# A change to a kernel

A Trainium2 kernel in raw Bass. Each change is traced through the code before it is run; then its result is given, and at the end why.

## The inputs

From the reference program:

~~~python
kernel_name = 'mk_seq_preln_d1_jaxref_r4_864439'
_drawn_inputs = setup_inputs
def setup_inputs(seed: int=0):
    np.random.seed(seed)
    _w = jnp.asarray
    def _L0_attn_setup():
        import jax, jax.numpy as jnp
        import numpy as np
        EPS = 1e-08
        def elu_feature_map(x):
            return jax.nn.elu(x) + 1.0
        key = jax.random.key(seed)
        ks = jax.random.split(key, 5)
        B, S, D = (2, 1024, 256)
        scale = 1.0 / np.sqrt(D).astype(np.float32)
        x = jax.random.normal(ks[0], (B, S, D), dtype=jnp.float32)
        Wq = jax.random.normal(ks[1], (D, D), dtype=jnp.float32) * scale
        Wk = jax.random.normal(ks[2], (D, D), dtype=jnp.float32) * scale
        Wv = jax.random.normal(ks[3], (D, D), dtype=jnp.float32) * scale
        Wo = jax.random.normal(ks[4], (D, D), dtype=jnp.float32) * scale
        return {'x': x, 'Wq': Wq, 'Wk': Wk, 'Wv': Wv, 'Wo': Wo}
    _L0_attn_in = _L0_attn_setup()
    def _L0_ffn_setup():
        import jax, jax.numpy as jnp
        import numpy as np
        E, H, I = (8, 256, 128)
        NG, TKG, TOPK = (4, 2, 4)
        SCALE = 2.5
        def _mlp(x, wg, wu, wd):
            return jax.nn.silu(x @ wg) * (x @ wu) @ wd
        key = jax.random.key(seed)
        ks = jax.random.split(key, 8)
        s = 0.02
        return {'hidden_states': jax.random.normal(ks[0], (32, 64, H), jnp.float32), 'gate_w': jax.random.normal(ks[1], (E, H), jnp.float32) * np.float32(np.sqrt(2.0 / H)), 'correction_bias': jnp.zeros((E,), jnp.float32), 'Wg': jax.random.normal(ks[2], (E, H, I), jnp.float32) * s, 'Wu': jax.random.normal(ks[3], (E, H, I), jnp.float32) * s, 'Wd': jax.random.normal(ks[4], (E, I, H), jnp.float32) * s, 'Wg_s': jax.random.normal(ks[5], (H, I), jnp.float32) * s, 'Wu_s': jax.random.normal(ks[6], (H, I), jnp.float32) * s, 'Wd_s': jax.random.normal(ks[7], (I, H), jnp.float32) * s}
    _L0_ffn_in = _L0_ffn_setup()
    _d = {'L0_attn_x': _L0_attn_in['x'], 'L0_attn_Wq': _L0_attn_in['Wq'], 'L0_attn_Wk': _L0_attn_in['Wk'], 'L0_attn_Wv': _L0_attn_in['Wv'], 'L0_attn_Wo': _L0_attn_in['Wo'], 'L0_ffn_gate_w': _L0_ffn_in['gate_w'], 'L0_ffn_correction_bias': _L0_ffn_in['correction_bias'], 'L0_ffn_Wg': _L0_ffn_in['Wg'], 'L0_ffn_Wu': _L0_ffn_in['Wu'], 'L0_ffn_Wd': _L0_ffn_in['Wd'], 'L0_ffn_Wg_s': _L0_ffn_in['Wg_s'], 'L0_ffn_Wu_s': _L0_ffn_in['Wu_s'], 'L0_ffn_Wd_s': _L0_ffn_in['Wd_s']}
    _x0 = _d['L0_attn_x']
    _d['L0_attn_x'] = jax.random.normal(jax.random.fold_in(jax.random.key(seed), 1), (16, 512, 256), dtype=_x0.dtype)
    del _x0
    return _d
def setup_inputs(seed=0):
    import zlib
    import numpy as np
    out = dict(_drawn_inputs(seed))
    spreads = {'L0_ffn_correction_bias': (0.0, 0.8)}
    factors = {'L0_attn_Wq': 4.311,
     'L0_ffn_gate_w': 4.889,
     'L0_ffn_Wg': 3.602,
     'L0_ffn_Wu': 3.56,
     'L0_ffn_Wd': 3.563,
     'L0_ffn_Wg_s': 4.876,
     'L0_ffn_Wu_s': 4.775,
     'L0_ffn_Wd_s': 4.799}
    for name, (base, spread) in spreads.items():
        noise = np.random.default_rng([zlib.crc32(name.encode()), seed]).standard_normal(out[name].shape)
        drawn = base * np.exp(spread * noise) if base else spread * noise
        out[name] = jnp.asarray(drawn.astype(out[name].dtype))
    for name, factor in factors.items():
        out[name] = (out[name] * factor).astype(out[name].dtype)
    return out
~~~

## The kernel

This version passes the check below. Parts that the changes do not touch are left out, as marked.

~~~python
import concourse.bass as bass
from concourse import mybir
from contextlib import ExitStack
import numpy as np
B, S, D = 16, 512, 256
H, DH = 16, 16
E, FF = 8, 128
GROUPS, TOP_GROUPS, TOP_K = 4, 2, 4
ROUTE_SCALE = 2.5
LN_EPS, ATT_EPS, ROUTE_EPS = 1e-5, 1e-8, 1e-20
P = 128
SUBS = S // P
RG = P // SUBS
KC = D // P
MH = P // DH
PAIRS = H // 2
PER_G = E // GROUPS
SLOTS = E + 1
HALF = SUBS // 2
ET, HR, CW, SM, XB = 3, 3, 4, 8, 2
BANKS = 6
WARM = 16
BEGIN, END = 3, B
STEP = {
# ... lines 25 to 28 left out
        k.0.0 q.0.0 k.1.0 up.2.2 down.6.3 up.1.2 q.1.0 down.7.3 down.8.3 scores.0.0 up.4.2 v.1.0 v.0.0
        gate.4.2 gate.5.2 state.0.0 gate.3.2 up.3.2
        """,
    "ACT": """
        split.5.3 split.3.3 split.4.3 gate.8.3 gate.7.3 wide.1.1 gate.6.3 ln1_apply.0.0 take.2.2 take.3.2
        split.8.3 split.7.3 split.6.3 route.0.2 take.0.0 take.1.0 gate.0.2 gate.1.2 at.1.1 gate.2.2 k.0.0
        k.1.0 q.0.0 at.0.1 q.1.0 q_split.0.0 split.0.2 v.1.0 split.2.2 v.0.0 split.1.2 gate.4.2 gate.3.2
        gate.5.2 q_split.1.0 wide.0.0
        """,
    "POOL": """
        split.2.3 weigh.3.3 weigh.4.3 weigh.5.3 rstd2.0.2 split.5.3 split.4.3 split.3.3 rstd1.0.0 weigh.6.3
        take.2.2 take.3.2 weigh.8.3 weigh.7.3 split.8.3 split.6.3 split.7.3 take.1.0 take.0.0 qk.0.0 qk.1.0
        split.0.2 weigh.2.2 weigh.1.2 split.1.2
        """,
    "DVE": """
        wo.0.2 wo.1.2 ln2_stats.0.2 mask.7.1 mask.5.1 ln2_apply.0.2 blocks.1.2 mask.6.1 mask.4.1 ln1_stats.0.0
        gate.6.3 gate.8.3 up.8.3 up.6.3 gate.7.3 state.1.1 blocks.0.0 up.7.3 mask.11.1 mask.8.1 mask.10.1
        mask.9.1 mask.12.1 mask.15.1 mask.14.1 mask.13.1 router.0.2 spread.0.1 route.0.2 gate.0.2 spread.1.1
        gate.1.2 mult.1.1 mult.0.1 rank0.0.2 rank1.0.2 k.0.0 up.0.2 gate.2.2 cum.0.0 q.0.0 up.2.2 k.1.0 up.1.2
        cum.1.0 blocks.2.0 q.1.0 result.0.3 mask.0.0 mask.2.0 at.0.1 mask.3.0 den.0.0 mask.1.0 den.1.0
        state.0.0 gate.4.2 at.1.1 gate.3.2 up.4.2 up.3.2 gate.5.2 up.5.2
        """,
    "SP": """
        load_x.0.0 put.1.2 get.1.2 put.0.0 get.0.0 cw_store.0.2 cw_load.1.2 cw_load.0.2 put.2.0 get.2.0
        cw_load.2.2 cw_load.3.2 store.0.3 cw_load.4.2 cw_load.6.2 cw_load.7.2 cw_load.5.2
        """,
}
FIRST = {
# ... lines 57 to 66 left out
    "ACT": """
        piece.0.0 piece.1.0 turn.1.0 turn.0.0 piece.2.0 v.1.0 piece.3.0 k.0.0 piece.4.0 piece.5.0 q.0.0 k.1.0
        q_split.0.0 q.1.0 mask.1.0 v.0.0 mask.3.0 k_turn.0.0 ln1_apply.0.1 mask.7.0 piece.6.0 turn.0.1
        turn.1.1 mask.5.0 q_split.1.0 k_turn.1.0 wide.0.0 mask.9.0 mask.11.0 mask.13.0 piece.7.0 mask.15.0
        k.0.1 q.0.1 wide.1.0 at.0.0 q_split.0.1 q.1.1 mask.1.1 mask.3.1 at.1.0 k.1.1 mask.5.1 mask.7.1
        q_split.1.1 k_turn.1.1 v.1.1 v.0.1 k_turn.0.1 mask.9.1 mask.11.1 piece.8.0 turn.3.0 turn.2.0 mask.13.1
        ln1_apply.0.2 gate.1.0 wide.0.1 mask.15.1 gate.2.0 turn.0.2 gate.0.0 piece.9.0 wide.1.1 route.0.0
        at.0.1 turn.1.2 k.0.2 q.0.2 split.0.0 q_split.0.2 k.1.2 at.1.1 v.1.2 k_turn.0.2 v.0.2 q.1.2 split.1.0
        gate.3.0 gate.4.0 split.2.0 k_turn.1.2 wide.0.2 gate.5.0 q_split.1.2
        """,
    "POOL": """
        rstd1.0.0 piece.1.0 piece.2.0 piece.3.0 piece.4.0 piece.5.0 rstd1.0.1 qk.0.0 mask.1.0 mask.3.0
        mask.7.0 mask.5.0 qk.1.0 mask.11.0 mask.13.0 mask.9.0 mask.15.0 piece.6.0 at.0.0 piece.7.0 at.1.0
        mask.1.1 qk.0.1 mask.3.1 mask.5.1 rstd2.0.0 mask.9.1 mask.7.1 rstd1.0.2 qk.1.1 piece.8.0 mask.13.1
        mask.11.1 mask.15.1 split.0.0 piece.9.0 weigh.1.0 qk.0.2 split.1.0 at.0.1 qk.1.2 weigh.2.0 at.1.1
        """,
    "DVE": """
        ln1_stats.0.0 ln1_apply.0.0 piece.0.0 turn.1.0 turn.0.0 ln1_stats.0.1 k.0.0 q.0.0 k.1.0 cum.0.0 q.1.0
        mask.2.0 mask.0.0 mask.4.0 mask.6.0 den.0.0 turn.1.1 turn.0.1 state.0.0 cum.1.0 mask.10.0 mask.8.0
        den.1.0 mask.14.0 spread.0.0 mask.12.0 k.0.1 mult.0.0 q.0.1 state.1.0 spread.1.0 mult.1.0 mask.2.1
        q.1.1 mask.0.1 cum.0.1 wo.0.0 k.1.1 wo.1.0 mask.4.1 ln2_stats.0.0 ln1_stats.0.2 state.0.1
        ln2_apply.0.0 mask.6.1 mask.8.1 mask.10.1 turn.3.0 turn.2.0 state.1.1 cum.1.1 mask.14.1 mask.12.1
        den.0.1 den.1.1 gate.1.0 spread.0.1 turn.0.2 router.0.0 mult.0.1 gate.2.0 gate.0.0 turn.1.2 route.0.0
        rank0.0.0 up.0.0 spread.1.1 rank1.0.0 q.0.2 k.0.2 mult.1.1 cum.0.2 up.1.0 k.1.2 cum.1.2 q.1.2 mask.2.2
        mask.3.2 up.2.0 mask.0.2 mask.1.2 den.0.2 gate.4.0 gate.3.0 den.1.2 state.0.2 gate.5.0 up.5.0 up.3.0
        up.4.0
        """,
    "SP": """
        load_x.0.0 consts.0.0 piece.0.0 piece.1.0 piece.2.0 load_x.0.1 piece.3.0 piece.4.0 piece.5.0 piece.6.0
        piece.7.0 load_x.0.2 piece.8.0 piece.9.0 cw_store.0.0 cw_load.3.0 cw_load.0.0 cw_load.2.0 cw_load.1.0
        cw_load.5.0 cw_load.4.0 cw_load.7.0 cw_load.6.0
        """,
}
LAST = {
# ... lines 101 to 122 left out
        weigh.2.14 rstd2.0.15 split.1.14 split.2.14 weigh.3.14 split.3.14 weigh.4.14 weigh.5.14 split.4.14
        split.5.14 take.2.15 weigh.6.14 take.3.15 split.6.14 weigh.8.14 weigh.7.14 split.7.14 split.8.14
        weigh.0.15 weigh.1.15 split.0.15 weigh.2.15 split.1.15 weigh.3.15 split.2.15 split.3.15 weigh.4.15
        weigh.5.15 split.4.15 split.5.15 split.6.15
        """,
    "DVE": """
        wo.0.14 wo.1.14 ln2_stats.0.14 mask.7.15 mask.4.15 mask.5.15 ln2_apply.0.14 gate.6.13 blocks.1.14
        mask.6.15 up.6.13 state.1.15 gate.8.13 up.8.13 gate.7.13 up.7.13 mask.8.15 mask.9.15 mask.11.15
        mask.10.15 mask.12.15 mask.13.15 mask.15.15 spread.1.15 router.0.14 spread.0.15 gate.0.14 mask.14.15
        route.0.14 rank0.0.14 rank1.0.14 up.0.14 result.0.13 mult.1.15 mult.0.15 gate.2.14 at.1.15 gate.1.14
        gate.3.14 at.0.15 up.1.14 up.2.14 wo.1.15 wo.0.15 ln2_stats.0.15 up.3.14 ln2_apply.0.15 blocks.1.15
        gate.4.14 gate.5.14 up.4.14 up.5.14 gate.6.14 up.6.14 gate.8.14 gate.7.14 up.8.14 up.7.14 router.0.15
        route.0.15 rank0.0.15 rank1.0.15 gate.1.15 gate.2.15 gate.0.15 up.0.15 up.2.15 up.1.15 result.0.14
# ... lines 136 to 145 left out
BANK = {
# ... lines 147 to 155 left out
BANKED = ("turn", "v", "k", "q", "k_turn", "state", "scores", "o", "wo", "router", "gate", "up")
def entries(text):
    return [(name, int(i), int(n)) for name, i, n in (entry.split(".") for entry in text.split())]
def program(engine):
    step = entries(STEP[engine])
    middle = [(name, i, t - lag) for t in range(BEGIN, END) for name, i, lag in step if 0 <= t - lag < B]
    return entries(FIRST[engine]) + middle + entries(LAST[engine])
def slot_weights(i, b):
    return (i + 1) % SLOTS if b == B - 1 else i
def fills(name, i):
    if name == "scores":
        return [("scores", 4 * i + g) for g in range(4)]
    if name == "values":
        return [("o", i // 2)] if i % 2 == 0 else []
    return [(name, i)] if name in BANKED else []
def nth(engine, names, per=1):
    count, table = 0, {}
    for name, i, b in program(engine):
        if name in names:
            count += per
            table[name, i, b] = count
    return table
def nth_of(engine, name, i, per=1):
    batches = [b for other, j, b in program(engine) if (other, j) == (name, i)]
    return {b: per * (n + 1) for n, b in enumerate(batches)}
def fill_counts():
    count, table = 0, {}
    for name, i, b in program("PE"):
        if name == "scores":
            for g in range(4):
                count += 1
                table["scores", 4 * i + g, b] = count
        elif name in BANKED or name in ("values", "inter"):
            count += 1
            table[name, i, b] = count
    return table
def bank_uses():
    count, table = [0] * BANKS, {}
    for name, i, b in program("PE"):
        for use in fills(name, i):
            count[BANK[use]] += 1
            table[use + (b,)] = count[BANK[use]]
    return table
FILLED, USES = fill_counts(), bank_uses()
TURNED = [{b for name, j, b in program("PE") if (name, j) == part} for part in (("turn", 0), ("turn", 2), ("k_turn", 0))]
def linear_attention_moe(nc, x, w_qkvo, w_gate_up, w_down, w_router, bias, consts, out):
    f32, f32r = mybir.dt.float32, mybir.dt.float32r
    ALU, ACT, AX = mybir.AluOpType, mybir.ActivationFunctionType, mybir.AxisListType
    ctx = ExitStack()
    with ctx:
        def sb(name, shape, dt=f32):
            return ctx.enter_context(nc.sbuf_tensor(name, shape, dt))
        def ps(name, shape):
            return ctx.enter_context(nc.psum_tensor(name, shape, f32))
        def sem(name):
            return ctx.enter_context(nc.semaphore(name))
        wa_hi, wa_lo = (sb(f"wa_{n}", [P, KC, 4 * D], f32r) for n in ("hi", "lo"))
        wg_hi, wg_lo = (sb(f"wg_{n}", [P, SLOTS, 2, KC, FF], f32r) for n in ("hi", "lo"))
        wd_hi, wd_lo = (sb(f"wd_{n}", [P, SLOTS, D], f32r) for n in ("hi", "lo"))
        wr = sb("wr", [P, KC, RG])
        bias_sb = sb("bias_sb", [P, E])
        cst = sb("cst", [P, CONST_COLS])
# ... lines 218 to 226 left out
        xa_hi, xa_lo = (sb(f"xa_{n}", [P, KC, S], f32r) for n in ("hi", "lo"))
        at_hi, at_lo = (sb(f"at_{n}", [P, KC, S], f32r) for n in ("hi", "lo"))
        num_t = sb("num_t", [P, KC, S])
        norm2 = num_t[:, :, :].rearrange("p k (a d) -> p (k a) d", d=D)
        xt_hi, xt_lo = ([sb(f"xt_{n}{i}", [P, KC, S], f32r) for i in range(2)] for n in ("hi", "lo"))
        kf, qf = sb("kf", [P, KC, S]), sb("qf", [P, KC, S])
        expo = sb("expo", [P, 2, S])
        norm1 = expo[:, :, :].rearrange("p k (a d) -> p (k a) d", d=D)
        landed = [t[:, :, :].rearrange("p h (a k n) -> p (h a) k n", k=KC, n=P) for t in (expo, num_t)]
        q_half = sb("q_half", [P, 2, S])
        blocks = sb("blocks", [P, SUBS * D])
        k_tok = sb("k_tok", [P, KC, SUBS - 1, P])
        v_win = sb("v_win", [P, SUBS, PAIRS, 3, DH])
        scores = sb("scores", [P, SM, 4, P])
        st = sb("st", [P, KC, SUBS - 1, P])
        cum = sb("cum", [P, KC, S])
        den = sb("den", [P, S // DH])
        rden = sb("rden", [P, KC, S // DH])
# ... lines 245 to 249 left out
        def compared(n):
            return compare[:, 0:SUBS * n, 0:2 * n].rearrange("p (s a) (t b) -> p s a t b", s=SUBS, t=2)
# ... lines 252 to 263 left out
        h_hi, h_lo = (sb(f"h_{n}", [P, HR, S], f32r) for n in ("hi", "lo"))
        bank = [ps(f"bank{i}", [P, S]) for i in range(BANKS)]
        y_bank = [ps(f"y_bank{i}", [P, 2, D]) for i in range(2)]
        cw_dram = nc.dram_tensor("cw_dram", [2, E, S], f32, kind="Internal").ap()
        x_dram = [nc.dram_tensor(f"x{i}_dram", [2, SUBS * D, P], f32, kind="Internal").ap() for i in (1, 2)]
        k_dram = nc.dram_tensor("k_dram", [2, KC * (SUBS - 1) * P, P], f32, kind="Internal").ap()
# ... lines 270 to 281 left out
        filled = sem("filled")
        drained = [sem(f"drained{i}") for i in range(BANKS)]
        down_done, half_done = sem("down_done"), sem("half_done")
        DOWN = nth("PE", ("down",))
# ... lines 286 to 292 left out
        h_lo_dve, H_LO_DVE = sem("h_lo_dve"), nth("DVE", ("split",))
        norm1_ready, NORM1 = sem("norm1_ready"), {("ln1_apply", 0, b): b + 1 for b in range(B)}
        turn_hi, TURN_HI = sem("turn_hi"), nth("ACT", ("turn",))
        relu_done, exp_done = sem("relu_done"), sem("exp_done")
        EXPO = nth("ACT", ("k", "q"))
        q_half_done, Q_HALF = sem("q_half_done"), nth("ACT", ("q_split",), 2)
        rden_wide, WIDE = sem("rden_wide"), nth("ACT", ("wide",))
        at_hi_done, AT_HI = sem("at_hi_done"), nth("ACT", ("at",))
        expn_done, EXPN = sem("expn_done"), nth("ACT", ("route",))
        tanh_done, TANH = sem("tanh_done"), nth("ACT", ("gate",))
        h_hi_done, H_HI = sem("h_hi_done"), nth("ACT", ("split",))
        var1_ready, VAR1 = sem("var1_ready"), nth("DVE", ("ln1_stats",), 2)
        var2_ready, VAR2 = sem("var2_ready"), nth("DVE", ("ln2_stats",))
# ... lines 306 to 320 left out
        GOT = [nth_of("SP", "get", i, 16) for i in range(3)]
# ... lines 322 to 324 left out
        def wait_for(eng, s, value):
            if value > shown.get((id(eng), id(s)), 0):
                eng.wait_ge(s, value)
                shown[id(eng), id(s)] = value
        def wait(eng, s, table, name, i, b):
            if b >= 0:
                wait_for(eng, s, table[name, i, b])
        def wait_filled(eng, name, i, b):
            wait(eng, filled, FILLED, name, i, b)
        def wait_drained(eng, name, i, b):
            if b >= 0:
                wait_for(eng, drained[BANK[name, i]], USES[name, i, b])
        def wait_free(eng, use, b):
            n = USES[use + (b,)] - 1
            if n > 0:
                wait_for(eng, drained[BANK[use]], n)
        def wait_blocks(eng, i, b):
            n = BLOCKED["blocks", i, b] - 1
            if n > 0:
                wait_for(eng, put_done, 64 * n)
        def wait_weighed(eng, i, b):
            if ("weigh", i, b) in WEIGHED:
                wait_for(eng, weighed, WEIGHED["weigh", i, b])
            else:
                wait_for(eng, weighed_dve, WEIGHED_DVE["weigh", i, b])
        def wait_h_lo(eng, i, b):
            if ("split", i, b) in H_LO:
                wait_for(eng, h_lo_done, H_LO["split", i, b])
            else:
                wait_for(eng, h_lo_dve, H_LO_DVE["split", i, b])
        def cw_extra(k):
            return scores[:, k - CW, :, :].rearrange("p a q -> p (a q)")
        def cw_buffer(eng, i, b):
            k = slot_weights(i, b) - 1
            if b == B - 1 and k >= CW:
                wait_for(eng, cw_last[k - CW], 16)
                return cw_extra(k)
            n = E * b + k
            wait_for(eng, cw_loaded[n % CW], 16 * (n // CW + 1))
            return cw_all[:, n % CW, :]
        def wait_at(eng, i, b):
            if b < 0:
                return
            if ("at", i, b) in AT_LO:
                wait_for(eng, at_lo_done, AT_LO["at", i, b])
            else:
                wait_for(eng, at_lo_pool, AT_POOL["at", i, b])
        def wait_normal(eng, which, b):
            for i in (2 * which, 2 * which + 1):
                if b in TURNED[which]:
                    wait_drained(eng, "turn", i, b)
                else:
                    wait_for(eng, taken_lo, TAKEN_LO["take", i, b])
        def slot(b, e, n):
            return divmod(SLOTS * b + e - n, SLOTS)
        GU = 2 * KC * FF
# ... lines 381 to 383 left out
        PIECES = [(w_qkvo[:, kc], 4 * D, wa_hi[:, kc], wa_lo[:, kc]) for kc in range(KC)]
# ... lines 385 to 394 left out
        NP, NS = len(PIECES), len(staging)
        staged = [sem(f"staged{n}") for n in range(NP)]
        GATE_PIECE = [KC + i // 2 for i in range(SLOTS)]
        DOWN_PIECE = [KC + (SLOTS + 1) // 2 + i // 4 for i in range(SLOTS)]
        def wait_split(eng, n):
            if ("piece", n, 0) in SPLIT_DVE:
                wait_for(eng, attn_split, SPLIT_DVE["piece", n, 0])
            else:
                wait_for(eng, split_lo, SPLIT_POOL["piece", n, 0])
# ... lines 404 to 406 left out
            def load_x(b):
                wait_drained(sp, "wo", 0, b - XB)
                wait_drained(sp, "wo", 1, b - XB)
                if b == 0:
                    sp.dma_start(x_in[0][:, 0:HALF, :], x_v[0][:, 0:HALF, :]).then_inc(x_half, 16)
                    sp.dma_start(x_in[0][:, HALF:SUBS, :], x_v[0][:, HALF:SUBS, :]).then_inc(x_loaded[0], 16)
                else:
                    sp.dma_start(x_in[b % XB][:, :, :], x_v[b]).then_inc(x_loaded[b % XB], 16)
# ... lines 415 to 471 left out
        def _(act):
            def weights_high(n):
                _, cols, hi, _ = PIECES[n]
                act.wait_ge(staged[n], 16)
                nc.scalar.activation(hi, staging[n % NS][:, 0:cols], ACT.Copy).then_inc(split_hi, 1)
            act.wait_ge(zeros_set, 1)
            nc.scalar.activation(warm[:, :], power, ACT.Tanh)
            for name, i, b in program("ACT"):
# ... lines 480 to 502 left out
                elif name == "take":
# ... lines 504 to 513 left out
                    nc.scalar.activation(dst[:, i % 2, :].rearrange("p (s n) -> p s n", n=P),
                                         landed[i // 2][:, :, i % 2, :], ACT.Copy).then_inc(taken_hi, 1)
                elif name == "v":
                    if b == 0:
                        act.wait_ge(zeros_set, 2)
                    act.wait_ge(filled, FILLED["v", i, b])
                    for j in range(4):
                        wait_filled(act, "values", j, b - 1)
                    for j in range(2):
                        wait_filled(act, "state", j, b - 1)
                    nc.scalar.activation(v_win[:, 2 * i:2 * i + 2, :, 0:3:2, :]
                                         .rearrange("p s g t d -> p (s g) t d"),
                                         bank[BANK["v", i]][:, :].rearrange("p (g t d) -> p g t d", t=2, d=DH),
                                         ACT.Copy).then_inc(drained[BANK["v", i]], 1)
                elif name in ("k", "q"):
                    e = int(name == "q")
                    act.wait_ge(filled, FILLED[name, i, b])
                    wait_drained(act, name, 1 - i, b if i == 1 else b - 1)
                    nc.scalar.activation(expo[:, e, :], bank[BANK[name, i]][:, :], ACT.Relu, scale=-1.0)\
# ... lines 533 to 536 left out
                elif name == "q_split":
                    act.wait_ge(drained[BANK["q", i]], USES["q", i, b])
                    if b == 0:
                        act.wait_ge(small_in, 48)
                    wait_filled(act, "scores", 11 - 8 * i, b if i == 1 else b - 1)
                    wait_filled(act, "scores", 15 - 8 * i, b if i == 1 else b - 1)
                    for j in range(2):
                        nc.scalar.activation(q_half[:, j, :], qf[:, i, :], ACT.Copy,
                                             scale=cst[:, C_EO + j:C_EO + j + 1]).then_inc(q_half_done, 1)
                elif name == "k_turn":
                    act.wait_ge(filled, FILLED["k_turn", i, b])
                    wait_filled(act, "state", i, b - 1)
                    nc.scalar.activation(k_tok[:, i, :, :].rearrange("p c d -> p (c d)"),
                                         bank[BANK["k_turn", i]][:, 0:(SUBS - 1) * P], ACT.Copy)\
                        .then_inc(drained[BANK["k_turn", i]], 1)
                elif name == "mask":
                    if b == 0:
                        wait_split(act, KC + 3)
                    act.wait_ge(filled, FILLED["scores", i, b])
                    wait_filled(act, "values", (i // 4 - 2) % 4, b if i >= 8 else b - 1)
                    nc.scalar.activation(scores[:, i % SM, :, :].rearrange("p h q -> p (h q)"),
                                         bank[BANK["scores", i]][:, :], ACT.Copy)\
                        .then_inc(drained[BANK["scores", i]], 1)
                elif name == "wide":
                    act.wait_ge(rden_done, RDEN["den", i, b])
                    nc.scalar.activation(cum[:, i, :].rearrange("p (a d) -> p a d", d=DH),
                                         rden[:, i, :].unsqueeze(2).broadcast_to([P, S // DH, DH]),
                                         ACT.Copy).then_inc(rden_wide, 1)
                elif name == "at":
                    act.wait_ge(drained[BANK["o", i]], USES["o", i, b])
                    wait_filled(act, "wo", 0, b - 1)
                    wait_filled(act, "wo", 1, b - 1)
                    nc.scalar.activation(at_hi[:, i, :], num_t[:, i, :], ACT.Copy).then_inc(at_hi_done, 1)
                elif name == "route":
                    act.wait_ge(drained[BANK["router", 0]], USES["router", 0, b])
                    wait(act, cw_ready, CW_READY, "rank1", 0, b - 1)
                    nc.scalar.activation(sig[:, :, :], logit[:, :, 0:E], ACT.Exp, scale=-1.0)\
                        .then_inc(expn_done, 1)
                elif name == "gate":
                    act.wait_ge(filled, FILLED["gate", i, b])
                    before, e = slot(b, i, ET)
                    if before >= 0:
# ... lines 579 to 581 left out
                elif name == "split":
                    if slot_weights(i, b) == 0:
                        act.wait_ge(drained[BANK["up", i]], USES["up", i, b])
                    else:
                        wait_weighed(act, i, b)
                    before, e = slot(b, i, HR)
                    wait(act, down_done, DOWN, "down", e, before)
                    nc.scalar.activation(h_hi[:, i % HR, :], et[:, i % ET, :], ACT.Copy).then_inc(h_hi_done, 1)
        @block.gpsimd
        def _(pool):
            nc.gpsimd.memset(power, -0.5).then_inc(zeros_set, 1)
            nc.gpsimd.memset(v_win[:, :, :, 1, :], 0.0).then_inc(zeros_set, 1)
            nc.gpsimd.memset(cw[:, :, :], 0.0).then_inc(zeros_set, 1)
            pool.wait_ge(zeros_set, 1)
            for name, i, b in program("POOL"):
                if name == "piece":
                    pool.wait_ge(split_hi, i + 1)
                    _, cols, hi, lo = PIECES[i]
                    nc.gpsimd.tensor_tensor(lo, staging[i % NS][:, 0:cols], hi.bitcast(f32), ALU.subtract)\
                        .then_inc(split_lo, 1)
                elif name == "rstd1":
                    pool.wait_ge(var1_ready, VAR1["ln1_stats", 0, b])
                    wait(pool, norm1_ready, NORM1, "ln1_apply", 0, b - 1)
                    nc.gpsimd.tensor_tensor(rstd1[:, :], veps1[:, :], power, ALU.pow).then_inc(rstd1_ready, 1)
                    pool.wait_ge(rstd1_ready, b + 1)
                    nc.gpsimd.tensor_tensor(shift1[:, :], minus_mean[:, :], rstd1[:, :], ALU.mult)\
                        .then_inc(shift_ready, 1)
                elif name == "take":
                    pool.wait_ge(taken_hi, TAKEN_HI["take", i, b])
                    dst, hi = (xa_lo, xa_hi) if i < 2 else (xt_lo[b % 2], xt_hi[b % 2])
                    nc.gpsimd.tensor_tensor(dst[:, i % 2, :].rearrange("p (s n) -> p s n", n=P),
                                            landed[i // 2][:, :, i % 2, :],
                                            hi[:, i % 2, :].bitcast(f32).rearrange("p (s n) -> p s n", n=P),
                                            ALU.subtract).then_inc(taken_lo, 1)
                elif name == "rstd2":
                    pool.wait_ge(var2_ready, VAR2["ln2_stats", 0, b])
                    wait(pool, norm2_ready, NORM2, "ln2_apply", 0, b - 1)
                    nc.gpsimd.tensor_tensor(rstd2[:, :], veps2[:, :], power, ALU.pow).then_inc(rstd2_ready, 1)
                elif name == "qk":
                    pool.wait_ge(cum_done, CUM["cum", i, b])
                    pool.wait_ge(drained[BANK["q", i]], USES["q", i, b])
                    nc.gpsimd.tensor_tensor(cum[:, i, :], cum[:, i, :], qf[:, i, :], ALU.mult).then_inc(qk_done, 1)
                elif name == "mask":
                    pool.wait_ge(drained[BANK["scores", i]], USES["scores", i, b])
                    nc.gpsimd.tensor_tensor(scores[:, i % SM, :, :], scores[:, i % SM, :, :],
                                            causal.unsqueeze(1).broadcast_to([P, 4, P]), ALU.mult).then_inc(masked, 1)
                elif name == "at":
                    pool.wait_ge(at_hi_done, AT_HI["at", i, b])
                    nc.gpsimd.tensor_tensor(at_lo[:, i, :], num_t[:, i, :], at_hi[:, i, :].bitcast(f32), ALU.subtract)\
                        .then_inc(at_lo_pool, 1)
                elif name == "weigh":
                    weights = cw_buffer(pool, i, b)
                    pool.wait_ge(drained[BANK["up", i]], USES["up", i, b])
                    nc.gpsimd.tensor_tensor(et[:, i % ET, :], et[:, i % ET, :], weights, ALU.mult).then_inc(weighed, 1)
                elif name == "split":
                    pool.wait_ge(h_hi_done, H_HI["split", i, b])
                    nc.gpsimd.tensor_tensor(h_lo[:, i % HR, :], et[:, i % ET, :], h_hi[:, i % HR, :].bitcast(f32),
                                            ALU.subtract).then_inc(h_lo_done, 1)
        @block.vector
        def _(dve):
            pair = sig_c[:, :, :].rearrange("p s (g t) -> p s g t", t=PER_G)
            own = [0]
            def link(ins):
                own[0] += 1
                ins.then_inc(chain, 1)
                dve.wait_ge(chain, own[0])
            def layernorm_stats(src, mv, veps, ready, loaded=None, value=0):
                for s in range(SUBS):
                    if loaded is not None and s == HALF:
                        dve.wait_ge(loaded, value)
                    last = nc.vector.bn_stats(stats[:, s, :], src[:, s, :])
                link(last)
                for j in range(SUBS):
                    last = nc.vector.bn_aggr(mv[:, j, :], stats[:, j, :])
                link(last)
                nc.vector.tensor_scalar(veps[:, :], mv[:, :, 1], LN_EPS, None, ALU.add).then_inc(ready, 1)
            def beaten(values, n, cmp, before, rank):
                other = values.unsqueeze(2).broadcast_to([P, SUBS, n, n])
                own_v = values.unsqueeze(3).broadcast_to([P, SUBS, n, n])
                nc.vector.tensor_tensor(cmp[:, :, :, 0, :], other, own_v, ALU.is_gt)
                link(nc.vector.tensor_tensor(cmp[:, :, :, 1, :], other, own_v, ALU.is_equal))
                link(nc.vector.tensor_tensor(cmp[:, :, :, 1, :], cmp[:, :, :, 1, :],
                                             before.unsqueeze(1).broadcast_to([P, SUBS, n, n]), ALU.mult))
                link(nc.vector.tensor_reduce(rank[:, :, :], cmp[:, :, :, :, :].rearrange("p s a t b -> p (s a) (t b)"),
                                             AX.X, ALU.add))
            link(nc.vector.memset(compare[:, :, DH:DH + 1], ATT_EPS))
            for name, i, b in program("DVE"):
# ... lines 669 to 693 left out
                    nc.vector.tensor_tensor(dst[:, i % 2, :], bank[BANK["turn", i]][:, :],
                                            hi[:, i % 2, :].bitcast(f32), ALU.subtract)\
                        .then_inc(drained[BANK["turn", i]], 1)
                elif name in ("k", "q"):
                    dve.wait_ge(exp_done, EXPO[name, i, b])
                    if name == "k":
                        if b - 1 in TURNED[2]:
                            wait_filled(dve, "k_turn", i, b - 1)
                        else:
                            wait(dve, blocked, BLOCKED, "blocks", 2, b - 1)
                        wait_filled(dve, "scores", 8 * i + 3, b - 1)
                        wait_filled(dve, "scores", 8 * i + 7, b - 1)
                        wait(dve, cum_done, CUM, "cum", i, b - 1)
                    else:
                        wait(dve, q_half_done, Q_HALF, "q_split", i, b - 1)
                        wait_filled(dve, "inter", 2 * i, b - 1)
                        wait_filled(dve, "inter", 2 * i + 1, b - 1)
                        wait(dve, qk_done, QK, "qk", i, b - 1)
                    dst = kf if name == "k" else qf
                    nc.vector.scalar_tensor_tensor(dst[:, i, :], bank[BANK[name, i]][:, :], 0.0,
                                                   expo[:, int(name == "q"), :], ALU.max, ALU.add)\
                        .then_inc(drained[BANK[name, i]], 1)
                elif name == "blocks":
                    wait_blocks(dve, i, b)
                    if i == 0:
                        dve.wait_ge(norm1_ready, NORM1["ln1_apply", 0, b])
                        src = expo
                    elif i == 1:
                        dve.wait_ge(norm2_ready, NORM2["ln2_apply", 0, b])
                        src = num_t
                    else:
                        dve.wait_ge(drained[BANK["k", 0]], USES["k", 0, b])
                        dve.wait_ge(drained[BANK["k", 1]], USES["k", 1, b])
                        src = kf
                    n = (SUBS - 1) * P if i == 2 else S
# ... lines 729 to 731 left out
                elif name == "state":
                    dve.wait_ge(filled, FILLED["state", i, b])
                    wait_filled(dve, "inter", 2 * i, b - 1)
                    wait_filled(dve, "inter", 2 * i + 1, b - 1)
                    nc.vector.tensor_tensor(st[:, i, :, :],
# ... lines 737 to 739 left out
                        .then_inc(drained[BANK["state", i]], 1)
                    dve.wait_ge(drained[BANK["state", i]], USES["state", i, b])
                    nc.vector.tensor_tensor(st[:, i, 1, :], st[:, i, 0, :], st[:, i, 1, :], ALU.add)\
                        .then_inc(state_done, 1)
# ... lines 744 to 746 left out
                elif name == "cum":
                    dve.wait_ge(drained[BANK["k", i]], USES["k", i, b])
                    wait(dve, rden_spread, SPREAD, "spread", i, b - 1)
                    nc.vector.tensor_tensor_scan(cum[:, i, :], one.broadcast_to([P, S]), kf[:, i, :], 0.0,
                                                 ALU.mult, ALU.add).then_inc(cum_done, 1)
                elif name == "mask":
                    if b == 0:
# ... lines 754 to 877 left out
        def _(pe):
            def product(dst, lhs, rhs, first, last, shared=False):
                (lh, ll), (rh, rl) = lhs, rhs
                for n, (l, r) in enumerate(((lh, rh), (lh, rl), (ll, rh))):
                    ins = nc.tensor.matmul(dst, l, r, start=first and n == 0, stop=last and n == 2,
                                           skip_group_check=shared)
                return ins
            def cols(parts, *index):
                return tuple(p[index] for p in parts)
            WA, WG, WD = (wa_hi, wa_lo), (wg_hi, wg_lo), (wd_hi, wd_lo)
            XA, AT = (xa_hi, xa_lo), (at_hi, at_lo)
            ALL = slice(None)
            pe.wait_ge(small_in, 48)
            for n in range(WARM):
                nc.tensor.transpose(bank[BANK["turn", 0]][:, 0:P], ident, ident)
            for name, i, b in program("PE"):
                XT = (xt_hi[b % 2], xt_lo[b % 2])
# ... lines 895 to 932 left out
                elif name in ("v", "wo"):
# ... lines 934 to 938 left out
                    if b == 0:
                        for n in range(KC):
                            wait_split(pe, n)
                    src = XA if name == "v" else AT
                    w0 = 2 * D if name == "v" else 3 * D
                    for j in range(2):
                        s = 2 * i + j
                        for kc in range(KC):
                            last = product(bk[:, j * D:(j + 1) * D], cols(src, ALL, kc, slice(s * P, (s + 1) * P)),
                                           cols(WA, ALL, kc, slice(w0, w0 + D)), kc == 0, kc == KC - 1)
                    last.then_inc(filled, 1)
                elif name in ("k", "q"):
                    w0 = (D if name == "k" else 0) + i * P
                    wait_normal(pe, 0, b)
                    if b == 0:
                        for n in range(KC):
                            wait_split(pe, n)
                    for kc in range(KC):
                        last = product(bk[:, :], cols(WA, ALL, kc, slice(w0, w0 + P)),
                                       cols(XA, ALL, kc, ALL), kc == 0, kc == KC - 1)
                    last.then_inc(filled, 1)
                elif name == "k_turn":
                    pe.wait_ge(drained[BANK["k", i]], USES["k", i, b])
                    for c in range(SUBS - 1):
                        last = nc.tensor.transpose(bk[:, c * P:(c + 1) * P], kf[:, i, c * P:(c + 1) * P], ident)
                    last.then_inc(filled, 1)
                elif name == "state":
                    if b in TURNED[2]:
                        pe.wait_ge(drained[BANK["k_turn", i]], USES["k_turn", i, b])
                    else:
                        pe.wait_ge(got[2], GOT[2][b])
                    pe.wait_ge(drained[BANK["v", 0]], USES["v", 0, b])
                    pe.wait_ge(drained[BANK["v", 1]], USES["v", 1, b])
                    for c in range(SUBS - 1):
                        last = nc.tensor.matmul(bk[:, c * P:(c + 1) * P].rearrange("p (g t d) -> p g t d", t=2, d=DH),
                                                k_tok[:, i, c, :], v_win[:, c, i * 4:(i + 1) * 4, 0:3:2, :],
                                                start=True, stop=True)
                    last.then_inc(filled, 1)
                elif name == "scores":
                    m, c0 = i // 2, 2 * (i % 2)
                    pe.wait_ge(drained[BANK["k", m]], USES["k", m, b])
                    pe.wait_ge(q_half_done, Q_HALF["q_split", m, b])
                    for j in range(2):
                        cs = slice((c0 + j) * P, (c0 + j + 1) * P)
                        for g in range(4):
                            rows = slice(32 * g, 32 * g + 32)
                            last = nc.tensor.matmul(
                                bank[BANK["scores", 4 * i + g]][:, j * 2 * P:(j + 1) * 2 * P]
                                .rearrange("p (h q) -> p h q", h=2),
                                kf[rows, m, cs], q_half[rows, :, cs], start=True, stop=True)
                            if j == 1:
                                last.then_inc(filled, 1)
                elif name == "values":
                    m = i // 2
                    for g in range(4):
                        pe.wait_ge(drained[BANK["scores", 4 * i + g]], USES["scores", 4 * i + g, b])
                        if ("mask", 4 * i + g, b) in MASKED:
                            pe.wait_ge(masked, MASKED["mask", 4 * i + g, b])
                    pe.wait_ge(drained[BANK["v", i % 2]], USES["v", i % 2, b])
                    for c in (2 * (i % 2), 2 * (i % 2) + 1):
                        for h in range(2):
                            for g in range(4):
                                last = nc.tensor.matmul(
# ... lines 1002 to 1004 left out
                                    start=(c == 0 and h == 0), stop=False, skip_group_check=True)
                    last.then_inc(filled, 1)
                elif name == "inter":
                    m = i // 2
                    pe.wait_ge(drained[BANK["q", m]], USES["q", m, b])
                    for c in ((1,), (2, 3))[i % 2]:
                        if c == 1:
                            pe.wait_ge(drained[BANK["state", m]], USES["state", m, b])
                        else:
                            pe.wait_ge(state_done, 2 * STATE["state", m, b] - 3 + c)
                        last = nc.tensor.matmul(bank[BANK["o", m]][:, c * P:(c + 1) * P], st[:, m, c - 1, :],
                                                qf[:, m, c * P:(c + 1) * P], start=False, stop=True,
                                                skip_group_check=True)
                    last.then_inc(filled, 1)
                elif name == "router":
                    wait_normal(pe, 1, b)
                    whole = [t.bitcast(f32) for t in (XT[0][:, :, :], XT[1][:, :, :])] if b in TURNED[1] else [None]
                    for n, src in enumerate(whole):
# ... lines 1023 to 1030 left out
C_IDENT = 0
C_CAUSAL = C_IDENT + P
C_BLOCK = C_CAUSAL + P
C_EO = C_BLOCK + P
C_TIE_E = C_EO + 2
C_TIE_G = C_TIE_E + E * E
C_ONE = C_TIE_G + GROUPS * GROUPS
CONST_COLS = C_ONE + 1
def constants():
    c = np.zeros((P, CONST_COLS), np.float32)
    p = np.arange(P)
    c[:, C_IDENT:C_IDENT + P] = np.eye(P)
    c[:, C_CAUSAL:C_CAUSAL + P] = p[None, :] >= p[:, None]
    c[:, C_BLOCK:C_BLOCK + P] = (p[:, None] // DH) == (p[None, :] // DH)
    c[:, C_EO] = (p // DH) % 2 == 0
    c[:, C_EO + 1] = (p // DH) % 2 == 1
    for at, n in ((C_TIE_E, E), (C_TIE_G, GROUPS)):
        c[:, at:at + n * n] = (np.arange(n)[None, :] < np.arange(n)[:, None]).reshape(-1)
    c[:, C_ONE] = 1.0
    return c
def kernel(**inputs):
# ... lines 1052 to 1055 left out
    gate = np.concatenate([g["ffn_Wg_s"][None], g["ffn_Wg"]])
    up = np.concatenate([g["ffn_Wu_s"][None], g["ffn_Wu"]])
# ... lines 1058 to 1070 left out
    for name, v in arrays.items():
        v = np.ascontiguousarray(v)
        ins[f"in_{name}"] = v
        args.append(nc.dram_tensor(f"in_{name}", v.shape, mybir.dt.from_np(v.dtype), kind="ExternalInput").ap())
    args.append(nc.dram_tensor("out_y", (B, S, D), mybir.dt.float32, kind="ExternalOutput").ap())
# ... lines 1076 to 1079 left out
~~~

## The check

Each version is built for the chip and then run in the instruction-level simulator with its race detector on. The run must end, and the outputs must be finite and agree with the reference within bounds. A version can fail by a data race, a semaphore race, a deadlock, NaN or inf, wrong values, a read of memory that it has not written, or a refusal by the build. The simulator fills memory that was never written with NaN and refuses most reads of bytes that still belong to an earlier tile.

## Change 1, to the kernel above

~~~diff
--- before.py
+++ after.py
@@ -32,12 +32,12 @@
     "ACT": """
         split.5.3 split.3.3 split.4.3 gate.8.3 gate.7.3 wide.1.1 gate.6.3 ln1_apply.0.0 take.2.2 take.3.2
         split.8.3 split.7.3 split.6.3 route.0.2 take.0.0 take.1.0 gate.0.2 gate.1.2 at.1.1 gate.2.2 k.0.0
-        k.1.0 q.0.0 at.0.1 q.1.0 q_split.0.0 split.0.2 v.1.0 split.2.2 v.0.0 split.1.2 gate.4.2 gate.3.2
+        k.1.0 k_split.0.0 q.0.0 at.0.1 q.1.0 k_split.1.0 q_split.0.0 split.0.2 v.1.0 split.2.2 v.0.0 split.1.2 gate.4.2 gate.3.2
         gate.5.2 q_split.1.0 wide.0.0
         """,
     "POOL": """
         split.2.3 weigh.3.3 weigh.4.3 weigh.5.3 rstd2.0.2 split.5.3 split.4.3 split.3.3 rstd1.0.0 weigh.6.3
-        take.2.2 take.3.2 weigh.8.3 weigh.7.3 split.8.3 split.6.3 split.7.3 take.1.0 take.0.0 qk.0.0 qk.1.0
+        take.2.2 take.3.2 weigh.8.3 weigh.7.3 split.8.3 split.6.3 split.7.3 take.1.0 take.0.0 qk.0.0 k_split.0.0 qk.1.0 k_split.1.0
         split.0.2 weigh.2.2 weigh.1.2 split.1.2
         """,
     "DVE": """
@@ -45,7 +45,7 @@
         gate.6.3 gate.8.3 up.8.3 up.6.3 gate.7.3 state.1.1 blocks.0.0 up.7.3 mask.11.1 mask.8.1 mask.10.1
         mask.9.1 mask.12.1 mask.15.1 mask.14.1 mask.13.1 router.0.2 spread.0.1 route.0.2 gate.0.2 spread.1.1
         gate.1.2 mult.1.1 mult.0.1 rank0.0.2 rank1.0.2 k.0.0 up.0.2 gate.2.2 cum.0.0 q.0.0 up.2.2 k.1.0 up.1.2
-        cum.1.0 blocks.2.0 q.1.0 result.0.3 mask.0.0 mask.2.0 at.0.1 mask.3.0 den.0.0 mask.1.0 den.1.0
+        cum.1.0 blocks.2.0 q.1.0 q_split.0.0 result.0.3 mask.0.0 mask.2.0 at.0.1 mask.3.0 den.0.0 mask.1.0 den.1.0 q_split.1.0
         state.0.0 gate.4.2 at.1.1 gate.3.2 up.4.2 up.3.2 gate.5.2 up.5.2
         """,
     "SP": """
@@ -71,14 +71,14 @@
         k.0.1 q.0.1 wide.1.0 at.0.0 q_split.0.1 q.1.1 mask.1.1 mask.3.1 at.1.0 k.1.1 mask.5.1 mask.7.1
         q_split.1.1 k_turn.1.1 v.1.1 v.0.1 k_turn.0.1 mask.9.1 mask.11.1 piece.8.0 turn.3.0 turn.2.0 mask.13.1
         ln1_apply.0.2 gate.1.0 wide.0.1 mask.15.1 gate.2.0 turn.0.2 gate.0.0 piece.9.0 wide.1.1 route.0.0
-        at.0.1 turn.1.2 k.0.2 q.0.2 split.0.0 q_split.0.2 k.1.2 at.1.1 v.1.2 k_turn.0.2 v.0.2 q.1.2 split.1.0
+        at.0.1 turn.1.2 k.0.2 k_split.0.2 q.0.2 split.0.0 q_split.0.2 k.1.2 at.1.1 v.1.2 k_turn.0.2 v.0.2 q.1.2 k_split.1.2 split.1.0
         gate.3.0 gate.4.0 split.2.0 k_turn.1.2 wide.0.2 gate.5.0 q_split.1.2
         """,
     "POOL": """
         rstd1.0.0 piece.1.0 piece.2.0 piece.3.0 piece.4.0 piece.5.0 rstd1.0.1 qk.0.0 mask.1.0 mask.3.0
         mask.7.0 mask.5.0 qk.1.0 mask.11.0 mask.13.0 mask.9.0 mask.15.0 piece.6.0 at.0.0 piece.7.0 at.1.0
         mask.1.1 qk.0.1 mask.3.1 mask.5.1 rstd2.0.0 mask.9.1 mask.7.1 rstd1.0.2 qk.1.1 piece.8.0 mask.13.1
-        mask.11.1 mask.15.1 split.0.0 piece.9.0 weigh.1.0 qk.0.2 split.1.0 at.0.1 qk.1.2 weigh.2.0 at.1.1
+        mask.11.1 mask.15.1 split.0.0 piece.9.0 weigh.1.0 qk.0.2 k_split.0.2 split.1.0 at.0.1 qk.1.2 k_split.1.2 weigh.2.0 at.1.1
         """,
     "DVE": """
         ln1_stats.0.0 ln1_apply.0.0 piece.0.0 turn.1.0 turn.0.0 ln1_stats.0.1 k.0.0 q.0.0 k.1.0 cum.0.0 q.1.0
@@ -87,8 +87,8 @@
         q.1.1 mask.0.1 cum.0.1 wo.0.0 k.1.1 wo.1.0 mask.4.1 ln2_stats.0.0 ln1_stats.0.2 state.0.1
         ln2_apply.0.0 mask.6.1 mask.8.1 mask.10.1 turn.3.0 turn.2.0 state.1.1 cum.1.1 mask.14.1 mask.12.1
         den.0.1 den.1.1 gate.1.0 spread.0.1 turn.0.2 router.0.0 mult.0.1 gate.2.0 gate.0.0 turn.1.2 route.0.0
-        rank0.0.0 up.0.0 spread.1.1 rank1.0.0 q.0.2 k.0.2 mult.1.1 cum.0.2 up.1.0 k.1.2 cum.1.2 q.1.2 mask.2.2
-        mask.3.2 up.2.0 mask.0.2 mask.1.2 den.0.2 gate.4.0 gate.3.0 den.1.2 state.0.2 gate.5.0 up.5.0 up.3.0
+        rank0.0.0 up.0.0 spread.1.1 rank1.0.0 q.0.2 q_split.0.2 k.0.2 mult.1.1 cum.0.2 up.1.0 k.1.2 cum.1.2 q.1.2 mask.2.2
+        mask.3.2 up.2.0 mask.0.2 mask.1.2 den.0.2 gate.4.0 gate.3.0 den.1.2 q_split.1.2 state.0.2 gate.5.0 up.5.0 up.3.0
         up.4.0
         """,
     "SP": """
@@ -233,8 +233,10 @@
         expo = sb("expo", [P, 2, S])
         norm1 = expo[:, :, :].rearrange("p k (a d) -> p (k a) d", d=D)
         landed = [t[:, :, :].rearrange("p h (a k n) -> p (h a) k n", k=KC, n=P) for t in (expo, num_t)]
-        q_half = sb("q_half", [P, 2, S])
+        k_hi, k_lo = (sb(f"k_{n}", [P, KC, S], f32r) for n in ("hi", "lo"))
+        q_hi, q_lo = (sb(f"q_{n}", [P, 2, S], f32r) for n in ("hi", "lo"))
         blocks = sb("blocks", [P, SUBS * D])
+        q_half = blocks[:, :].rearrange("p (j n) -> p j n", j=2)
         k_tok = sb("k_tok", [P, KC, SUBS - 1, P])
         v_win = sb("v_win", [P, SUBS, PAIRS, 3, DH])
         scores = sb("scores", [P, SM, 4, P])
@@ -296,6 +298,10 @@
         relu_done, exp_done = sem("relu_done"), sem("exp_done")
         EXPO = nth("ACT", ("k", "q"))
         q_half_done, Q_HALF = sem("q_half_done"), nth("ACT", ("q_split",), 2)
+        k_hi_done, K_HI = sem("k_hi_done"), nth("ACT", ("k_split",))
+        k_lo_done, K_LO = sem("k_lo_done"), nth("POOL", ("k_split",))
+        q_lo_done, Q_LO = sem("q_lo_done"), nth("DVE", ("q_split",))
+        UNSPLIT = min(b for _, _, b in K_HI)
         rden_wide, WIDE = sem("rden_wide"), nth("ACT", ("wide",))
         at_hi_done, AT_HI = sem("at_hi_done"), nth("ACT", ("at",))
         expn_done, EXPN = sem("expn_done"), nth("ACT", ("route",))
@@ -342,6 +348,9 @@
             n = BLOCKED["blocks", i, b] - 1
             if n > 0:
                 wait_for(eng, put_done, 64 * n)
+            else:
+                for j in range(4):
+                    wait_filled(eng, "scores", j, UNSPLIT - 1)
         def wait_weighed(eng, i, b):
             if ("weigh", i, b) in WEIGHED:
                 wait_for(eng, weighed, WEIGHED["weigh", i, b])
@@ -540,9 +549,15 @@
                         act.wait_ge(small_in, 48)
                     wait_filled(act, "scores", 11 - 8 * i, b if i == 1 else b - 1)
                     wait_filled(act, "scores", 15 - 8 * i, b if i == 1 else b - 1)
+                    dst = q_hi[:, :, :] if ("k_split", i, b) in K_HI else q_half
                     for j in range(2):
-                        nc.scalar.activation(q_half[:, j, :], qf[:, i, :], ACT.Copy,
+                        nc.scalar.activation(dst[:, j, :], qf[:, i, :], ACT.Copy,
                                              scale=cst[:, C_EO + j:C_EO + j + 1]).then_inc(q_half_done, 1)
+                elif name == "k_split":
+                    act.wait_ge(drained[BANK["k", i]], USES["k", i, b])
+                    wait_filled(act, "scores", 8 * i + 3, b - 1)
+                    wait_filled(act, "scores", 8 * i + 7, b - 1)
+                    nc.scalar.activation(k_hi[:, i, :], kf[:, i, :], ACT.Copy).then_inc(k_hi_done, 1)
                 elif name == "k_turn":
                     act.wait_ge(filled, FILLED["k_turn", i, b])
                     wait_filled(act, "state", i, b - 1)
@@ -613,6 +628,10 @@
                                             landed[i // 2][:, :, i % 2, :],
                                             hi[:, i % 2, :].bitcast(f32).rearrange("p (s n) -> p s n", n=P),
                                             ALU.subtract).then_inc(taken_lo, 1)
+                elif name == "k_split":
+                    pool.wait_ge(k_hi_done, K_HI["k_split", i, b])
+                    nc.gpsimd.tensor_tensor(k_lo[:, i, :], kf[:, i, :], k_hi[:, i, :].bitcast(f32), ALU.subtract)\
+                        .then_inc(k_lo_done, 1)
                 elif name == "rstd2":
                     pool.wait_ge(var2_ready, VAR2["ln2_stats", 0, b])
                     wait(pool, norm2_ready, NORM2, "ln2_apply", 0, b - 1)
@@ -704,6 +723,8 @@
                         wait_filled(dve, "scores", 8 * i + 3, b - 1)
                         wait_filled(dve, "scores", 8 * i + 7, b - 1)
                         wait(dve, cum_done, CUM, "cum", i, b - 1)
+                        if ("k_split", i, b - 1) in K_LO:
+                            dve.wait_ge(k_lo_done, K_LO["k_split", i, b - 1])
                     else:
                         wait(dve, q_half_done, Q_HALF, "q_split", i, b - 1)
                         wait_filled(dve, "inter", 2 * i, b - 1)
@@ -713,6 +734,12 @@
                     nc.vector.scalar_tensor_tensor(dst[:, i, :], bank[BANK[name, i]][:, :], 0.0,
                                                    expo[:, int(name == "q"), :], ALU.max, ALU.add)\
                         .then_inc(drained[BANK[name, i]], 1)
+                elif name == "q_split":
+                    dve.wait_ge(q_half_done, Q_HALF["q_split", i, b])
+                    for j in range(2):
+                        last = nc.vector.scalar_tensor_tensor(q_lo[:, j, :], qf[:, i, :], cst[:, C_EO + j:C_EO + j + 1],
+                                                              q_hi[:, j, :].bitcast(f32), ALU.mult, ALU.subtract)
+                    last.then_inc(q_lo_done, 1)
                 elif name == "blocks":
                     wait_blocks(dve, i, b)
                     if i == 0:
@@ -976,18 +1003,26 @@
                     last.then_inc(filled, 1)
                 elif name == "scores":
                     m, c0 = i // 2, 2 * (i % 2)
-                    pe.wait_ge(drained[BANK["k", m]], USES["k", m, b])
-                    pe.wait_ge(q_half_done, Q_HALF["q_split", m, b])
+                    if ("k_split", m, b) in K_LO:
+                        pe.wait_ge(k_lo_done, K_LO["k_split", m, b])
+                        pe.wait_ge(q_lo_done, Q_LO["q_split", m, b])
+                        pairs = ((k_hi, q_hi[:, :, :]), (k_hi, q_lo[:, :, :]), (k_lo, q_hi[:, :, :]))
+                    else:
+                        pe.wait_ge(drained[BANK["k", m]], USES["k", m, b])
+                        pe.wait_ge(q_half_done, Q_HALF["q_split", m, b])
+                        pairs = ((kf, q_half),)
                     for j in range(2):
                         cs = slice((c0 + j) * P, (c0 + j + 1) * P)
-                        for g in range(4):
-                            rows = slice(32 * g, 32 * g + 32)
-                            last = nc.tensor.matmul(
-                                bank[BANK["scores", 4 * i + g]][:, j * 2 * P:(j + 1) * 2 * P]
-                                .rearrange("p (h q) -> p h q", h=2),
-                                kf[rows, m, cs], q_half[rows, :, cs], start=True, stop=True)
-                            if j == 1:
-                                last.then_inc(filled, 1)
+                        for n, (keys, queries) in enumerate(pairs):
+                            for g in range(4):
+                                rows = slice(32 * g, 32 * g + 32)
+                                last = nc.tensor.matmul(
+                                    bank[BANK["scores", 4 * i + g]][:, j * 2 * P:(j + 1) * 2 * P]
+                                    .rearrange("p (h q) -> p h q", h=2),
+                                    keys[rows, m, cs], queries[rows, :, cs],
+                                    start=n == 0, stop=n == len(pairs) - 1)
+                                if j == 1 and n == len(pairs) - 1:
+                                    last.then_inc(filled, 1)
                 elif name == "values":
                     m = i // 2
                     for g in range(4):
~~~

### Trace

1. The diff in order.
 - ACT, POOL and DVE STEP gain `k_split.i.0` (ACT, POOL) and `q_split.i.0` (DVE).
 - FIRST gains `k_split.0.2`, `k_split.1.2` on ACT and POOL, and `q_split.0.2`, `q_split.1.2` on DVE.
 - Buffers: `k_hi`, `k_lo`, `q_hi`, `q_lo`, each 4096 bytes per partition in f32r. `q_half` becomes a view of `blocks`.
 - Semaphores: `k_hi_done`, `k_lo_done`, `q_lo_done`, and the constant `UNSPLIT`.
 - `wait_blocks` gains scores waits for the first use.
 - ACT `q_split` picks its destination. ACT and POOL gain a `k_split` body, DVE a `q_split` body, and DVE `k` one extra wait.
 - PE `scores` issues three products into the same score banks.

2. Which batches split? FIRST gives b=2. STEP has lag 0 over t=3..15, giving b=3..15. So `K_HI` and `K_LO` both cover 2..15 and `UNSPLIT` is 2. `Q_LO` on DVE covers the same batches. LAST is left out in part, but all 16 batches are already covered, with 0 and 1 on the old path. No `K_LO[...]` or `Q_LO[...]` lookup misses a key.

3. The alias. `blocks` has SUBS*D = 1024 columns, and `"p (j n) -> p j n", j=2` gives [P, 2, 512], the old shape. Only batches 0 and 1 write `q_half`. FIRST for DVE holds no `blocks`, so the first one is `blocks.1.2` at t=3, which is (1, b=1). Its new waits use keys `("scores", 0..3, 1)`. Those are the four groups of scores i=0 only, not i=0..3. Can scores i=3 of batch 1 still be reading? FIRST for DVE has `mult.0.1` and `mult.1.1` before t=3, and `mask.14.1` too. The DVE mask and mult bodies are left out. PE `values` waits for the drained scores before it fills o, and per the Trainium skill's TensorE page matmuls complete in program order. A mult that needs the finished o bank comes after those reads. No failure is shown by the printed lines.

4. Space. The growth is 16384 bytes less the old `q_half` of 4096, so 12288 per partition. The printed declarations omit lines 218 to 226, 245 to 249 and 252 to 263, where `x_in`, `et` and others are declared, and some may be views. The total cannot be formed, although the kernel is large.

5. Are the operands legal? ACT Copy from f32 SBUF to f32r SBUF follows `at_hi`. POOL subtract reads SBUF only. DVE `scalar_tensor_tensor` takes qf, a [P,1] scalar from `cst` and `q_hi.bitcast(f32)`, all starting at partition 0. PE reads f32r pairs, hi and lo on both sides. Every score group starts with n == 0 and stops at n == 2. For each j the four g write different banks. The three products for one j finish before the next j begins, so a `start` does not fall inside another open group of that bank. The score arithmetic is sound.

6. Buffer reuse. ACT `k_split` i,b waits for scores 8i+3 and 8i+7 of b-1 before overwriting `k_hi`. PE entered those scores only after `k_lo_done` of b-1, so POOL's read of `k_hi` is over as well. DVE `k` of b waits for `K_LO[..., b - 1]`, which protects `kf`. `q_hi` is reused between i=0 and i=1. `wait_filled(act, "scores", 11 - 8 * i, ...)` and its pair give scores 3 and 7 for i=1, and PE reached them only past `Q_LO["q_split", 0, b]`. `q_lo` is protected through DVE's wait on `q_half_done` for i=1, since ACT increments it after those score waits. No race found.

7. Queue order in a steady step, t=5 with b=5. ACT runs k.0, k.1, k_split.0, q.0, at.0.1, q.1, k_split.1, q_split.0. DVE runs k.0, cum.0, q.0, k.1, q.1, q_split.0. ACT `k_split.0` needs DVE k.0, which needs only ACT k.0. ACT `k.1` already waited for that drain. ACT `k_split.1` needs DVE k.1, which stands behind DVE q.0, which needs ACT q.0, already issued. DVE `q_split.0` needs ACT `q_split.0`, with every ACT predecessor satisfiable. This part closes.

8. Steady `q_split.1`. ACT has gate.4.2, gate.3.2, gate.5.2 before it. DVE puts `q_split.1.0` before state.0.0 and gate.4.2. Could PE gate.3.2 need a bank that DVE drains later? PE holds up.4, gate.4, gate.5, state.0, gate.3: five of six banks. `BANK` is left out, so this stays open and carries no weight.

9. Queue order in FIRST, b=2. ACT: `turn.1.2 k.0.2 k_split.0.2 q.0.2 split.0.0 q_split.0.2 k.1.2`. DVE: `rank0.0.0 up.0.0 ... q.0.2 q_split.0.2 k.0.2`. Here DVE handles q before k, unlike STEP. Before the change this was harmless, because ACT issued k.0.2 and q.0.2 back to back without needing DVE k.0.2. Does the inserted entry change that?
 - ACT `k_split.0.2` runs `act.wait_ge(drained[BANK["k", i]], USES["k", i, b])` with i=0, b=2. That value counts the drain of this very fill. The increment is on DVE's `scalar_tensor_tensor` for k.0.2.
 - DVE k.0.2 sits behind DVE q.0.2 in the same instruction stream.
 - DVE q.0.2 runs `dve.wait_ge(exp_done, EXPO[name, i, b])`. `EXPO` counts ACT k and q entries, so its value includes ACT q.0.2.
 - ACT q.0.2 sits behind ACT `k_split.0.2`.

10. Could something else meet either wait? `EXPO` for q.0.2 is one above that for k.0.2, and later ACT entries are behind the same stall. For the k bank, a later fill must first pass `wait_free`, which requires this drain, so the count cannot arrive early. The cycle is ACT k_split.0.2 → DVE k.0.2 → DVE q.0.2 → ACT q.0.2 → ACT k_split.0.2.

11. A second knot stands beside it: DVE `q_split.0.2` precedes DVE k.0.2 and waits for ACT `q_split.0.2`, also behind ACT `k_split.0.2`. POOL `k_split.0.2` and the later score fills of batch 2 stall behind the same place.

12. Weighing. The cycle is fixed by the printed queue orders and two printed waits, so it holds on every schedule, once batches 0 and 1 are past this point. The unsummed SBUF total is the one earlier risk, and it cannot be shown. Step 8 is unproven and later. The forecast is a deadlock at batch 2, with ACT held at `k_split.0.2` and DVE at `q.0.2`.

Verdict before the run: it deadlocks (chance of passing: 3 in 100).

### Result

The version deadlocked.

~~~text
DeadlockException: Deadlock detected!
simulate(): machine quiescent with 35 timeline(s) still parked — deadlock:
  core 0 I-1104: parked on SemWait { wait: SyncWait { sync_type: semaphore, id: 124, ant_name: Some("drained4"), wait_mode: sem_ge_imm, wait_value: Some(13), wait_reg: None }, receive_overhead_ns: 8 }
  core 0 I-2799: parked on SemWait { wait: SyncWait { sync_type: semaphore, id: 148, ant_name: Some("h_hi_done"), wait_mode: sem_ge_imm, wait_value: Some(1), wait_reg: None }, receive_overhead_ns: 35 }
  core 0 I-4128: parked on SemWait { wait: SyncWait { sync_type: semaphore, id: 139, ant_name: Some("exp_done"), wait_mode: sem_ge_imm, wait_value: Some(10), wait_reg: None }, receive_overhead_ns: 11 }
  core 0 I-80: parked on SemWait { wait: SyncWait { sync_type: semaphore, id: 104, ant_name: Some("split_lo"), wait_mode: sem_ge_imm, wait_value: Some(9), wait_reg: None }, receive_overhead_ns: 0 }
  core 0 I-8647: parked on SemWait { wait: SyncWait { sync_type: semaphore, id: 122, ant_name: Some("drained2"), wait_mode: sem_ge_imm, wait_value: Some(14), wait_reg: None }, receive_overhead_ns: 29 }
[cut]
~~~

## Trying a fix

Step 9 found the stop the message shows: I-4128, on exp_done for 10, fits DVE `q.0.2` behind ACT `k_split.0.2`; drained4 for 13 likely names the k bank. The list is cut. Step 11 needs ACT `k_split.0.2` after `q_split.0.2`; DVE `q_split.1` carries the same slip.

~~~diff
--- before.py
+++ after.py
@@ -42,9 +42,9 @@
         """,
     "DVE": """
-        wo.0.2 wo.1.2 ln2_stats.0.2 mask.7.1 mask.5.1 ln2_apply.0.2 blocks.1.2 mask.6.1 mask.4.1 ln1_stats.0.0
+        wo.0.2 wo.1.2 ln2_stats.0.2 mask.7.1 q_split.1.1 mask.5.1 ln2_apply.0.2 blocks.1.2 mask.6.1 mask.4.1 ln1_stats.0.0
         gate.6.3 gate.8.3 up.8.3 up.6.3 gate.7.3 state.1.1 blocks.0.0 up.7.3 mask.11.1 mask.8.1 mask.10.1
         mask.9.1 mask.12.1 mask.15.1 mask.14.1 mask.13.1 router.0.2 spread.0.1 route.0.2 gate.0.2 spread.1.1
         gate.1.2 mult.1.1 mult.0.1 rank0.0.2 rank1.0.2 k.0.0 up.0.2 gate.2.2 cum.0.0 q.0.0 up.2.2 k.1.0 up.1.2
-        cum.1.0 blocks.2.0 q.1.0 q_split.0.0 result.0.3 mask.0.0 mask.2.0 at.0.1 mask.3.0 den.0.0 mask.1.0 den.1.0 q_split.1.0
+        cum.1.0 blocks.2.0 q.1.0 q_split.0.0 result.0.3 mask.0.0 mask.2.0 at.0.1 mask.3.0 den.0.0 mask.1.0 den.1.0
         state.0.0 gate.4.2 at.1.1 gate.3.2 up.4.2 up.3.2 gate.5.2 up.5.2
         """,
@@ -72,5 +72,5 @@
         q_split.1.1 k_turn.1.1 v.1.1 v.0.1 k_turn.0.1 mask.9.1 mask.11.1 piece.8.0 turn.3.0 turn.2.0 mask.13.1
         ln1_apply.0.2 gate.1.0 wide.0.1 mask.15.1 gate.2.0 turn.0.2 gate.0.0 piece.9.0 wide.1.1 route.0.0
-        at.0.1 turn.1.2 k.0.2 k_split.0.2 q.0.2 split.0.0 q_split.0.2 k.1.2 at.1.1 v.1.2 k_turn.0.2 v.0.2 q.1.2 k_split.1.2 split.1.0
+        at.0.1 turn.1.2 k.0.2 q.0.2 split.0.0 q_split.0.2 k_split.0.2 k.1.2 at.1.1 v.1.2 k_turn.0.2 v.0.2 q.1.2 k_split.1.2 split.1.0
         gate.3.0 gate.4.0 split.2.0 k_turn.1.2 wide.0.2 gate.5.0 q_split.1.2
         """,
@@ -79,5 +79,5 @@
         mask.7.0 mask.5.0 qk.1.0 mask.11.0 mask.13.0 mask.9.0 mask.15.0 piece.6.0 at.0.0 piece.7.0 at.1.0
         mask.1.1 qk.0.1 mask.3.1 mask.5.1 rstd2.0.0 mask.9.1 mask.7.1 rstd1.0.2 qk.1.1 piece.8.0 mask.13.1
-        mask.11.1 mask.15.1 split.0.0 piece.9.0 weigh.1.0 qk.0.2 k_split.0.2 split.1.0 at.0.1 qk.1.2 k_split.1.2 weigh.2.0 at.1.1
+        mask.11.1 mask.15.1 split.0.0 piece.9.0 weigh.1.0 k_split.0.2 qk.0.2 split.1.0 at.0.1 qk.1.2 k_split.1.2 weigh.2.0 at.1.1
         """,
     "DVE": """
@@ -89,5 +89,5 @@
         den.0.1 den.1.1 gate.1.0 spread.0.1 turn.0.2 router.0.0 mult.0.1 gate.2.0 gate.0.0 turn.1.2 route.0.0
         rank0.0.0 up.0.0 spread.1.1 rank1.0.0 q.0.2 q_split.0.2 k.0.2 mult.1.1 cum.0.2 up.1.0 k.1.2 cum.1.2 q.1.2 mask.2.2
-        mask.3.2 up.2.0 mask.0.2 mask.1.2 den.0.2 gate.4.0 gate.3.0 den.1.2 q_split.1.2 state.0.2 gate.5.0 up.5.0 up.3.0
+        mask.3.2 up.2.0 mask.0.2 mask.1.2 den.0.2 gate.4.0 gate.3.0 den.1.2 state.0.2 gate.5.0 up.5.0 up.3.0
         up.4.0
         """,
@@ -127,5 +127,5 @@
         """,
     "DVE": """
-        wo.0.14 wo.1.14 ln2_stats.0.14 mask.7.15 mask.4.15 mask.5.15 ln2_apply.0.14 gate.6.13 blocks.1.14
+        wo.0.14 wo.1.14 ln2_stats.0.14 mask.7.15 q_split.1.15 mask.4.15 mask.5.15 ln2_apply.0.14 gate.6.13 blocks.1.14
         mask.6.15 up.6.13 state.1.15 gate.8.13 up.8.13 gate.7.13 up.7.13 mask.8.15 mask.9.15 mask.11.15
         mask.10.15 mask.12.15 mask.13.15 mask.15.15 spread.1.15 router.0.14 spread.0.15 gate.0.14 mask.14.15
~~~

ACT can issue `q_split.0.2` before it needs DVE `k.0.2`. DVE takes `q_split.1` behind mask 7, whose scores fill ACT `q_split.1` needs; two score fills cannot fit in six banks, so that mask comes before scores 2. Lag 1 covers batches 2 to 14, and LAST adds 15. POOL `k_split.0.2` no longer waits for `cum.0.2`. The left-out PE order and a race or accuracy fault hidden by the stop remain the risks. Chance of passing: 77 in 100.

The patched version passed the check.

The run confirms that the reordered queues end and the outputs agree, in the simulator, not on a chip. The patch cures both deadlocks and gives up DVE's early `q_split.1`. The try's "Step 11 needs" is too strong, though step 11 itself holds: ACT `k_split.0.2` could stand right behind `q.0.2` if DVE `q_split.0.2` followed `k.0.2`. The POOL swap was not tested alone, and its use rests on a guess at the left-out PE order.

## Why change 1 failed

The rule comes from the code: a wait holds everything behind it in its queue. Before the change ACT reached `q.0.2` with no wait on DVE `k.0.2` ahead of it, so DVE's order of q before k did no harm.

The second rule concerns banks. A fill that a wait needs can come only if the fills before it find free banks, so a wait must not stand ahead of drains without which those fills find no free bank. DVE `q_split.1.0` stood so; before the change only ACT waited there.

The code settles that a chip would hang as well: the emitted waits are the same (not run).

The trace in hindsight. The forecast was right. Steps 9 and 10 decided it.

Step 8, "stays open and carries no weight", and step 12, "unproven", are false. ACT `q_split.1` waits for scores 7 of its batch, which PE fills only in the next step: the printed end of PE's STEP has no `scores.1.0` after `k.0.0`, and in the left-out lines before it the entry would wait for a k that PE has yet to fill. Before that is done PE fills up.4, state.0, up.3 and score groups 4 to 7. By its queue DVE takes all seven after `q_split.1.0`, against `BANKS = 6`; its `up` and `mask` bodies are left out, but STEP for ACT and POOL has neither entry. This second deadlock lay behind the first; no run shows it alone. The patched version lacks it: `q_split.1.1` follows `mask.7.1`.

Step 7, "needs only ACT k.0", is false: DVE `k` also waits for scores, for `k_turn` or `blocked`, for `cum_done` and for `k_lo_done`.

Step 3's mult and step 5's "different banks" rest on left-out lines. For step 3 a printed wait settles it: DVE `k.1.2` waits for scores 11 and 15 of batch 1 before `blocks.1.2`. The passing run settles space.

To carry over. When a wait on another engine's result is inserted into hand-ordered queues, check every hand-written section for whether that result's own inputs stand behind the new wait. Count too the fills that must stay undrained across it against the number of banks.
